# Moving the last two fused-weight products into the first score phase, with a new PSUM bank choice and one lowered wait

A Trainium2 kernel in raw Bass, reviewed for correctness before it was run.

## The reference

~~~python
import numpy as np
import jax
import jax.numpy as jnp
def _softmax(x, axis=-1):
    return jax.nn.softmax(x, axis=axis)
def _gelu(x):
    return jax.nn.gelu(x, approximate=True)
def _silu(x):
    return jax.nn.silu(x)
def _sigmoid(x):
    return jax.nn.sigmoid(x)
def _layernorm(x, axis=-1, eps=1e-05):
    m = jnp.mean(x, axis=axis, keepdims=True)
    v = jnp.var(x, axis=axis, keepdims=True)
    return (x - m) / jnp.sqrt(v + eps)
def _scatter_add(tgt, idx, src, axis=0):
    return tgt.at[idx].add(src)
def _segment_sum(src, seg, n):
    return jax.ops.segment_sum(src, seg, n)
kernel_name = 'mk_adaln_attn_ffn_d1_seqx_r8_3f3c92'
def setup_inputs(seed: int=0):
    np.random.seed(seed)
    _w = jnp.asarray
    def _rec_inputs():
        import jax
        import jax.numpy as jnp
        _rk = jax.random.key(seed)
        x = -0.000125 + 0.9999 * jax.random.normal(jax.random.fold_in(_rk, 1), (8, 128, 512), jnp.float32)
        _lenS = 128 - jax.random.randint(jax.random.fold_in(_rk, 7), (8,), 0, max(1, 128 // 4) + 1, jnp.int32)
        _lenS2 = 128 - jax.random.randint(jax.random.fold_in(_rk, 8), (8,), 0, max(1, 128 // 4) + 1, jnp.int32)
        itok_B_3_7 = jax.random.randint(jax.random.fold_in(_rk, 11), (8,), 3, 8, jnp.int32)
        itok_B_0_2 = jax.random.randint(jax.random.fold_in(_rk, 12), (8,), 0, 3, jnp.int32)
        return (x, itok_B_3_7, itok_B_0_2)
    x, itok_B_3_7, itok_B_0_2 = _rec_inputs()
    def _L0_cond_setup():
        import jax, jax.numpy as jnp
        import numpy as np
        MAX_LORAS, OUT, IN = (8, 512, 512)
        B, S = (4, 256)
        key = jax.random.key(seed)
        k1, k2, k3 = jax.random.split(key, 3)
        x = jax.random.normal(k1, (B, S, IN), dtype=jnp.float32)
        weight = jax.random.normal(k2, (MAX_LORAS, OUT, IN), dtype=jnp.float32) * 0.02
        adapter_ids = jax.random.randint(k3, (B,), 0, MAX_LORAS, dtype=jnp.int32)
        return {'x': x, 'weight': weight, 'adapter_ids': adapter_ids}
    _L0_cond_all = _L0_cond_setup()
    _L0_cond_in = {k: v for k, v in _L0_cond_all.items() if k in ('weight',)}
    del _L0_cond_all
    def _L0_attn_setup():
        import jax, jax.numpy as jnp
        import numpy as np
        D_IN = 512
        D_OUT = 512
        HEADS = 32
        KV_GROUPS = 8
        HEAD_DIM = D_OUT // HEADS
        GROUP_SIZE = HEADS // KV_GROUPS
        CONTEXT_LEN = 512
        ROPE_BASE = 10000.0
        BATCH, TOKENS = (1, 256)
        def _rope_tables(context_length, head_dim, theta_base):
            inv_freq = 1.0 / theta_base ** (np.arange(0, head_dim, 2)[:head_dim // 2].astype(np.float32) / head_dim)
            pos = np.arange(context_length, dtype=np.float32)
            angles = pos[:, None] * inv_freq[None, :]
            angles = np.concatenate([angles, angles], axis=1)
            return (jnp.asarray(np.cos(angles), jnp.float32), jnp.asarray(np.sin(angles), jnp.float32))
        def _apply_rope(x, cos, sin):
            hd = x.shape[-1]
            x1, x2 = (x[..., :hd // 2], x[..., hd // 2:])
            rotated = jnp.concatenate([-x2, x1], axis=-1)
            return x * cos + rotated * sin
        key = jax.random.key(seed)
        kx, kq, kk, kv, ko = jax.random.split(key, 5)
        s = 0.02
        x = jax.random.normal(kx, (BATCH, TOKENS, D_IN), jnp.float32)
        Wq = jax.random.normal(kq, (D_IN, D_OUT), jnp.float32) * s
        Wk = jax.random.normal(kk, (D_IN, KV_GROUPS * HEAD_DIM), jnp.float32) * s
        Wv = jax.random.normal(kv, (D_IN, KV_GROUPS * HEAD_DIM), jnp.float32) * s
        Wo = jax.random.normal(ko, (D_OUT, D_OUT), jnp.float32) * s
        cos, sin = _rope_tables(CONTEXT_LEN, HEAD_DIM, ROPE_BASE)
        return {'x': x, 'Wq': Wq, 'Wk': Wk, 'Wv': Wv, 'Wo': Wo, 'cos': cos, 'sin': sin}
    _L0_attn_all = _L0_attn_setup()
    _L0_attn_in = {k: v for k, v in _L0_attn_all.items() if k in ('Wq', 'Wk', 'Wv', 'Wo', 'cos', 'sin')}
    del _L0_attn_all
    def _L0_cond2_setup():
        import jax, jax.numpy as jnp
        import numpy as np
        B, S, D_IN, D_OUT = (4, 256, 512, 512)
        R, NUM_LABELERS = (32, 5)
        LORA_SCALING = 16 / 32
        key = jax.random.key(seed)
        k1, k2, k3, k4, k5 = jax.random.split(key, 5)
        x = jax.random.normal(k1, (B, S, D_IN), dtype=jnp.float32)
        labeler_index = jax.random.randint(k2, (B,), 0, NUM_LABELERS, dtype=jnp.int64)
        W = jax.random.normal(k3, (D_OUT, D_IN), dtype=jnp.float32) * 0.02
        lora_A = jax.random.normal(k4, (NUM_LABELERS, D_IN, R), dtype=jnp.float32) * 0.02
        lora_B_w = jax.random.normal(k5, (D_OUT, R), dtype=jnp.float32) * 0.02
        return {'x': x, 'labeler_index': labeler_index, 'W': W, 'lora_A': lora_A, 'lora_B_w': lora_B_w}
    _L0_cond2_all = _L0_cond2_setup()
    _L0_cond2_in = {k: v for k, v in _L0_cond2_all.items() if k in ('W', 'lora_A', 'lora_B_w')}
    del _L0_cond2_all
    def _L0_ffn_setup():
        import jax, jax.numpy as jnp
        import numpy as np
        NUM_EXPERTS = 8
        TOP_K = 2
        RANK = 16
        LORA_ALPHA = 32
        SCALING = LORA_ALPHA / RANK
        key = jax.random.key(seed)
        ks = jax.random.split(key, 6)
        B, S, D_IN, D_OUT = (4, 256, 512, 512)
        x = jax.random.normal(ks[0], (B, S, D_IN), dtype=jnp.float32)
        W_base = jax.random.normal(ks[1], (D_OUT, D_IN), dtype=jnp.float32) * 0.02
        b_base = jax.random.normal(ks[2], (D_OUT,), dtype=jnp.float32) * 0.02
        W_router = jax.random.normal(ks[3], (NUM_EXPERTS, D_IN), dtype=jnp.float32) * 0.02
        A = jax.random.normal(ks[4], (NUM_EXPERTS, RANK, D_IN), dtype=jnp.float32) * 0.02
        Bm = jax.random.normal(ks[5], (D_OUT, RANK), dtype=jnp.float32) * 0.02
        Bm = jnp.broadcast_to(Bm, (NUM_EXPERTS, D_OUT, RANK)) * jnp.arange(1, NUM_EXPERTS + 1, dtype=jnp.float32)[:, None, None] * 0.2
        return {'x': x, 'W_base': W_base, 'b_base': b_base, 'W_router': W_router, 'A': A, 'B': Bm}
    _L0_ffn_all = _L0_ffn_setup()
    _L0_ffn_in = {k: v for k, v in _L0_ffn_all.items() if k in ('W_base', 'b_base', 'W_router', 'A', 'B')}
    del _L0_ffn_all
    return {'x': x, 'itok_B_3_7': itok_B_3_7, 'itok_B_0_2': itok_B_0_2, 'L0_cond_weight': _L0_cond_in['weight'], 'L0_attn_Wq': _L0_attn_in['Wq'], 'L0_attn_Wk': _L0_attn_in['Wk'], 'L0_attn_Wv': _L0_attn_in['Wv'], 'L0_attn_Wo': _L0_attn_in['Wo'], 'L0_attn_cos': _L0_attn_in['cos'], 'L0_attn_sin': _L0_attn_in['sin'], 'L0_cond2_W': _L0_cond2_in['W'], 'L0_cond2_lora_A': _L0_cond2_in['lora_A'], 'L0_cond2_lora_B_w': _L0_cond2_in['lora_B_w'], 'L0_ffn_W_base': _L0_ffn_in['W_base'], 'L0_ffn_b_base': _L0_ffn_in['b_base'], 'L0_ffn_W_router': _L0_ffn_in['W_router'], 'L0_ffn_A': _L0_ffn_in['A'], 'L0_ffn_B': _L0_ffn_in['B']}
def reference(x, itok_B_3_7, itok_B_0_2, L0_cond_weight, L0_attn_Wq, L0_attn_Wk, L0_attn_Wv, L0_attn_Wo, L0_attn_cos, L0_attn_sin, L0_cond2_W, L0_cond2_lora_A, L0_cond2_lora_B_w, L0_ffn_W_base, L0_ffn_b_base, L0_ffn_W_router, L0_ffn_A, L0_ffn_B):
    import jax
    import jax.numpy as jnp
    def _L0_cond_ref(x, weight, adapter_ids):
        import jax, jax.numpy as jnp
        import numpy as np
        MAX_LORAS, OUT, IN = (8, 512, 512)
        B, S = (4, 256)
        w = weight[adapter_ids]
        return jnp.einsum('bsi,boi->bso', x, w)
    def _L0_attn_ref(x, Wq, Wk, Wv, Wo, cos, sin):
        import jax, jax.numpy as jnp
        import numpy as np
        D_IN = 512
        D_OUT = 512
        HEADS = 32
        KV_GROUPS = 8
        HEAD_DIM = D_OUT // HEADS
        GROUP_SIZE = HEADS // KV_GROUPS
        CONTEXT_LEN = 512
        ROPE_BASE = 10000.0
        BATCH, TOKENS = (1, 256)
        def _rope_tables(context_length, head_dim, theta_base):
            inv_freq = 1.0 / theta_base ** (np.arange(0, head_dim, 2)[:head_dim // 2].astype(np.float32) / head_dim)
            pos = np.arange(context_length, dtype=np.float32)
            angles = pos[:, None] * inv_freq[None, :]
            angles = np.concatenate([angles, angles], axis=1)
            return (jnp.asarray(np.cos(angles), jnp.float32), jnp.asarray(np.sin(angles), jnp.float32))
        def _apply_rope(x, cos, sin):
            hd = x.shape[-1]
            x1, x2 = (x[..., :hd // 2], x[..., hd // 2:])
            rotated = jnp.concatenate([-x2, x1], axis=-1)
            return x * cos + rotated * sin
        B, T, _ = x.shape
        q = (x @ Wq).reshape(B, T, HEADS, HEAD_DIM).transpose(0, 2, 1, 3)
        k = (x @ Wk).reshape(B, T, KV_GROUPS, HEAD_DIM).transpose(0, 2, 1, 3)
        v = (x @ Wv).reshape(B, T, KV_GROUPS, HEAD_DIM).transpose(0, 2, 1, 3)
        cos_t, sin_t = (cos[:T], sin[:T])
        q = _apply_rope(q, cos_t, sin_t)
        k = _apply_rope(k, cos_t, sin_t)
        qg = q.reshape(B, KV_GROUPS, GROUP_SIZE, T, HEAD_DIM)
        scores = jnp.einsum('bgptd,bgsd->bgpts', qg, k)
        causal = jnp.triu(jnp.ones((T, T), bool), k=1)
        scores = jnp.where(causal, -jnp.inf, scores)
        weights = jax.nn.softmax(scores / jnp.sqrt(jnp.float32(HEAD_DIM)), axis=-1)
        ctx = jnp.einsum('bgpts,bgsd->bgptd', weights, v)
        ctx = ctx.reshape(B, HEADS, T, HEAD_DIM).transpose(0, 2, 1, 3).reshape(B, T, D_OUT)
        return ctx @ Wo
    def _L0_cond2_ref(x, labeler_index, W, lora_A, lora_B_w):
        import jax, jax.numpy as jnp
        import numpy as np
        B, S, D_IN, D_OUT = (4, 256, 512, 512)
        R, NUM_LABELERS = (32, 5)
        LORA_SCALING = 16 / 32
        base = jnp.einsum('bsi,oi->bso', x, W)
        labelers_A = lora_A[labeler_index]
        low = jnp.einsum('bsi,bir->bsr', x, labelers_A)
        delta = jnp.einsum('bsr,or->bso', low, lora_B_w) * LORA_SCALING
        return base + delta
    def _L0_ffn_ref(x, W_base, b_base, W_router, A, B):
        import jax, jax.numpy as jnp
        import numpy as np
        NUM_EXPERTS = 8
        TOP_K = 2
        RANK = 16
        LORA_ALPHA = 32
        SCALING = LORA_ALPHA / RANK
        bs, seq, d_in = x.shape
        T = bs * seq
        xf = x.reshape(T, d_in)
        base = xf @ W_base.T + b_base
        logits = xf @ W_router.T
        rw, sel = jax.lax.top_k(logits, TOP_K)
        rw = jax.nn.softmax(rw, axis=-1)
        onehot = jax.nn.one_hot(sel, NUM_EXPERTS, dtype=rw.dtype)
        w = jnp.einsum('tk,tke->te', rw, onehot)
        h = jnp.einsum('td,erd->ter', xf, A)
        lora = jnp.einsum('ter,te,eor->to', h, w, B) * SCALING
        return (base + lora).reshape(bs, seq, -1)
    x = x + _L0_attn_ref(_L0_cond_ref(x, L0_cond_weight, itok_B_3_7), L0_attn_Wq, L0_attn_Wk, L0_attn_Wv, L0_attn_Wo, L0_attn_cos, L0_attn_sin)
    x = x + _L0_ffn_ref(_L0_cond2_ref(x, itok_B_0_2, L0_cond2_W, L0_cond2_lora_A, L0_cond2_lora_B_w), L0_ffn_W_base, L0_ffn_b_base, L0_ffn_W_router, L0_ffn_A, L0_ffn_B)
    return x
_drawn_inputs = setup_inputs
def setup_inputs(seed=0):
    import zlib
    import numpy as np
    out = dict(_drawn_inputs(seed))
    spreads = {}
    factors = {'L0_cond_weight': 2.94,
     'L0_attn_Wq': 8.0,
     'L0_attn_Wk': 8.0,
     'L0_attn_Wv': 2.905,
     'L0_attn_Wo': 2.96,
     'L0_attn_cos': 8.0,
     'L0_attn_sin': 8.0,
     'L0_cond2_lora_A': 4.674,
     'L0_cond2_lora_B_w': 4.578,
     'L0_ffn_b_base': 2.905,
     'L0_ffn_W_router': 2.757}
    for name, (base, spread) in spreads.items():
        noise = np.random.default_rng([zlib.crc32(name.encode()), seed]).standard_normal(out[name].shape)
        drawn = base * np.exp(spread * noise) if base else spread * noise
        out[name] = jnp.asarray(drawn.astype(out[name].dtype))
    for name, factor in factors.items():
        out[name] = (out[name] * factor).astype(out[name].dtype)
    return out
~~~

## The kernel before

This version passed the check below.

Parts that the change does not touch are left out, as marked.

~~~python
from contextlib import ExitStack
import concourse.bass as bass
from concourse import mybir
ALU = mybir.AluOpType
ACT = mybir.ActivationFunctionType
AX_X = mybir.AxisListType.X
AX_XY = mybir.AxisListType.XY
F32 = mybir.dt.float32
F32R = mybir.dt.float32r
U32 = mybir.dt.uint32
I32 = mybir.dt.int32
BF16 = mybir.dt.bfloat16
P = 128
MASKED = -3.0e38
def build_program(nc, x, x_t, cond_ids, lora_ids, cond_w_t, w_q, w_kv, w_o, cos, sin, w2, lora_a, lora_b,
                  base_t, base_bias, router_t, experts_a_t, experts_b, out):
    BATCH, T, D = x.shape
    assert T == P
    KT = D // P
    HD = cos.shape[1]
    KV = w_kv.shape[1] // 2
    GROUPS = KV // HD
    PER = D // KV
    HEADS = GROUPS * PER
    PAIRS = GROUPS // 2
    TILE = 2 * HD
    assert KV == P and TILE == 32 and PAIRS == 4 and PER == 4
    EXPERTS = router_t.shape[1]
    RANK = experts_a_t.shape[1] // EXPERTS
    LR = lora_a.shape[2]
    GATES = EXPERTS + EXPERTS * RANK
    NCOND, NLORA = cond_w_t.shape[0], lora_a.shape[0]
    QK = D + KV
    QKV = D + 2 * KV
    FFN = GATES + D
    HALF = FFN // 2
    LEFT = D - HALF
    SCORE_SCALE = float(HD) ** -0.5
    LORA_SCALE = 16 / 32
    MOE_SCALE = 32 / 16
    with ExitStack() as ctx:
        def sb(name, shape, dt=F32):
            return ctx.enter_context(nc.sbuf_tensor(name, shape, dt))
        def sem(name):
            return ctx.enter_context(nc.semaphore(name))
        assert P // LR == 4
        LOW_X, LOW_B, LOW_A = 1, 2, 3
# ... lines 48 to 52 left out
        bank = [ctx.enter_context(nc.psum_tensor(f"bank{i}", [P, 512], F32)) for i in range(8)]
        s_ps = bank[0:4]
        c_ps, d_ps, x_ps, y_ps = bank[4:8]
        SIDE = slice(D - P, D)
        qkv_w = pair("qkv_w", [P, KT, QKV])
# ... lines 58 to 71 left out
        w2_w = Pair(*(late[:, n * KT * D:(n + 1) * KT * D].rearrange("p (k n) -> p k n", k=KT) for n in range(2)))
        split = lambda n: late[:, n * D:(n + 1) * D].rearrange("p (k n) -> p k n", k=KT)
        ctx_t = Pair(split(0), split(1))
        x1_t = Pair(split(2), split(3))
# ... lines 76 to 132 left out
        hidden = sb("hidden", [P, EXPERTS * RANK])
        out_sb = sb("out_sb", [P, D])
        ids_in, tables_in, bias_in = sem("ids_in"), sem("tables_in"), sem("bias_in")
        cond_in, xt_in, x_in, a_in = sem("cond_in"), sem("xt_in"), sem("x_in"), sem("a_in")
        qkv_in = [sem(f"qkv_in{k}") for k in range(KT)]
        cond_first_in = [sem(f"cond_first_in{k}") for k in range(KT)]
        w2_in = [sem(f"w2_in{k}") for k in range(KT)]
        base_in = [sem(f"base_in{k}") for k in range(KT)]
        o_in, ffn_in, b_in, lb_in = sem("o_in"), sem("ffn_in"), sem("b_in"), sem("lb_in")
        out_free = sem("out_free")
        zeroed, tables_made, owns_made, sin_signed = (sem("zeroed"), sem("tables_made"), sem("owns_made"),
                                                      sem("sin_signed"))
        qkv_hi, o_hi, w2_hi, ffn_hi, b_hi = sem("qkv_hi"), sem("o_hi"), sem("w2_hi"), sem("ffn_hi"), sem("b_hi")
        qkv_lo, o_lo, w2_lo, ffn_lo, b_lo = sem("qkv_lo"), sem("o_lo"), sem("w2_lo"), sem("ffn_lo"), sem("b_lo")
        lb_hi, lb_lo, fused, fused_hi, fused_lo = (sem("lb_hi"), sem("lb_lo"), sem("fused"), sem("fused_hi"),
                                                   sem("fused_lo"))
        cond_hi, cond_lo, cond_lo_first, xt_hi, xt_lo = (sem("cond_hi"), sem("cond_lo"), sem("cond_lo_first"),
                                                         sem("xt_hi"), sem("xt_lo"))
        a_hi, a_lo = sem("a_hi"), sem("a_lo")
        c_done, c_copied, ct_done, ct_hi, ct_lo = (sem("c_done"), sem("c_copied"), sem("ct_done"), sem("ct_hi"),
                                                   sem("ct_lo"))
        q_done, kv_done, rope_q, rope_k, qk_ready, v_ready = (sem("q_done"), sem("kv_done"), sem("rope_q"),
                                                              sem("rope_k"), sem("qk_ready"), sem("v_ready"))
        qkt_done, q_hi, q_lo, k_hi, k_lo = sem("qkt_done"), sem("q_hi"), sem("q_lo"), sem("k_hi"), sem("k_lo")
        scored, maxed, max_split, max_t, max_spread = (sem("scored"), sem("maxed"), sem("max_split"), sem("max_t"),
                                                       sem("max_spread"))
        scored_t, exped, ctx_done = sem("scored_t"), sem("exped"), sem("ctx_done")
        ctx_turned, inverted, ctx_scaled, ctx_normed, ctx_hi, ctx_lo = (
            sem("ctx_turned"), sem("inverted"), sem("ctx_scaled"), sem("ctx_normed"), sem("ctx_hi"), sem("ctx_lo"))
        attn_done, x1_ready, x1b_ready = sem("attn_done"), sem("x1_ready"), sem("x1b_ready")
        x1t_done, x1t_hi, x1t_lo = sem("x1t_done"), sem("x1t_hi"), sem("x1t_lo")
        low_done, low_hi, low_lo = sem("low_done"), sem("low_hi"), sem("low_lo")
        base_done = sem("base_done")
        gates_done, gating, top_exped, x_base_added, hidden_ready = (
            sem("gates_done"), sem("gating"), sem("top_exped"), sem("x_base_added"), sem("hidden_ready"))
        ht_done, ht_hi, ht_lo, ffn_done, out_ready = (sem("ht_done"), sem("ht_hi"), sem("ht_lo"), sem("ffn_done"),
                                                      sem("out_ready"))
        FUSED = 2 * (KT + 1)
        ctx_ps = lambda r, e: ((c_ps, s_ps[0]) if r == LAST else (y_ps, c_ps) if r == LAST - 1 else (c_ps, d_ps))[e]
        attn_ps = lambda r: s_ps[1] if r == LAST else y_ps if r == LAST - 1 else x_ps
        max_ps = lambda t: d_ps if t == LAST else c_ps
        left_ps = lambda r: s_ps[2] if r == LAST else c_ps
        base_ps = lambda r: s_ps[0] if r == LAST else c_ps
        right_ps = lambda r: s_ps[3] if r == LAST else x_ps
        fused_cols = (slice(0, HALF), slice(HALF, FFN))
        fused_ps = lambda n: (x_ps, c_ps)[n % 2][:, 0:HALF]
        four_times = lambda t: t[:, :, :].unsqueeze(2).broadcast_to([P, KT, P // LR, LR])
        f32 = lambda ap: ap.bitcast(F32)
        flat = lambda t: t[:, :, :].rearrange("p a b -> p (a b)")
        ROUNDS = range(1, BATCH - 1)
        LAST = BATCH - 1
        batch = lambda b: 0 <= b < BATCH
        tile_rows = lambda j: slice(j * TILE, (j + 1) * TILE)
        block = ctx.enter_context(nc.Block())
        @block.sync
        def _(sp):
            def load_condition(g):
                n = sp.value_load(ids[0:1, g:g + 1], min_val=0, max_val=NCOND - 1)
                if g == 1:
                    sp.wait_ge(cond_lo_first, KT)
                else:
                    sp.wait_ge(cond_lo, KT * (g - 1))
                sp.wait_ge(xt_lo, g)
                sp.dma_start(cond_raw[:, :, :],
                             cond_w_t[bass.ds(n, 1), :, :].rearrange("a (k p) o -> p (a k) o", p=P)
                             ).then_inc(cond_in, 16)
                sp.dma_start(xt_raw[:, :, :], x_t[g:g + 1, :, :].rearrange("a (k p) s -> p (a k) s", p=P)
                             ).then_inc(xt_in, 16)
            def load_batch(b):
                n = sp.value_load(ids[0:1, b + BATCH:b + BATCH + 1], min_val=0, max_val=NLORA - 1)
                if b > 0:
                    sp.wait_ge(a_lo, b)
                sp.dma_start(a_raw[:, :, :], lora_a[bass.ds(n, 1), :, :].rearrange("a (k p) r -> p (a k) r", p=P)
                             ).then_inc(a_in, 16)
                if b > 0:
                    sp.wait_ge(x1_ready, b)
                sp.dma_start(x_nat[:, :], x[b:b + 1, :, :].rearrange("a s d -> s (a d)")).then_inc(x_in, 16)
            def store(q):
                sp.wait_ge(out_ready, q + 1)
                sp.dma_start(out[q:q + 1, :, :].rearrange("a s d -> s (a d)"), out_sb[:, :]).then_inc(out_free, 16)
            stage_qkv = stage_a[:, :].rearrange("p (k n) -> p k n", k=KT)
            stage_ffn = stage_d[:, :].rearrange("p (k n) -> p k n", k=KT)
            def first_loads():
                sp.dma_start(ids[0:1, 0:BATCH], cond_ids.rearrange("(a n) -> a n", a=1)).then_inc(ids_in, 16)
                sp.dma_start(ids[0:1, BATCH:2 * BATCH], lora_ids.rearrange("(a n) -> a n", a=1)).then_inc(ids_in, 16)
                sp.dma_start(xt_raw[:, :, :], x_t[0:1, :, :].rearrange("a (k p) s -> p (a k) s", p=P)
                             ).then_inc(xt_in, 16)
                sp.dma_start(lora_b_raw[:, :, :], lora_b.rearrange("(k p) r -> p k r", p=P)).then_inc(lb_in, 16)
                for src, at in ((router_t, 0), (experts_a_t, EXPERTS)):
                    sp.dma_start(stage_ffn[:, :, at:at + src.shape[1]], src.rearrange("(k p) n -> p k n", p=P)
                                 ).then_inc(ffn_in, 16)
# ... lines 224 to 248 left out
            for t in ROUNDS:
                f, q, g = t + 1, t - 2, t + 2
                if batch(f) and batch(g):
                    load_condition(g)
                if batch(q):
# ... lines 254 to 262 left out
        def _(pool):
# ... lines 264 to 323 left out
            for t in ROUNDS:
                f, r, g = t + 1, t - 1, t + 2
                prep = batch(f) and batch(g)
                if t == 1:
                    split_output()
# ... lines 329 to 347 left out
        def _(act):
# ... lines 349 to 353 left out
            def split_condition(g, ks):
                for k in ks:
                    if g == 0:
                        act.wait_ge(cond_first_in[k], 16)
                    else:
                        act.wait_ge(cond_in, 16 * g)
                    copy(cond_w.hi[:, k, :], cond_raw[:, k, :]).then_inc(cond_hi, 1)
# ... lines 361 to 369 left out
            def split_ffn(k):
                act.wait_ge(ffn_in, 32)
                act.wait_ge(base_in[k], 16)
                copy(ffn_w.hi[:, k, :], stage_d[:, k * FFN:(k + 1) * FFN]).then_inc(ffn_hi, 1)
            def split_fused(n):
                act.wait_ge(fused, n + 1)
                to = lora_g[:, fused_cols[n % 2]] if n < 2 else fused_w.hi[:, n // 2 - 1, fused_cols[n % 2]]
                copy(to, fused_ps(n)).then_inc(fused_hi, 1)
            def split_output():
                act.wait_ge(o_in, 16)
# ... lines 380 to 423 left out
                copy(flat(q_t[f % 2].hi), y_ps[:, :], SCORE_SCALE).then_inc(q_hi, 1)
            def exp_scores(t, e):
                if t == 0:
                    act.wait_ge((qkv_lo, ffn_lo)[e], KT)
                if t > 0:
                    act.wait_ge(ctx_done, 2 * t - 1 + e)
                for j in range(PAIRS):
                    act.wait_ge(scored_t, 8 * t + PAIRS * e + j + 1)
                    nc.scalar.activation(probs_t[e][j], s_ps[j][:, :], ACT.Exp).then_inc(exped, 1)
            def split_x1(r):
                act.wait_ge(x1t_done, r + 1)
                copy(flat(x1_t.hi), attn_ps(r)[:, :]).then_inc(x1t_hi, 1)
            def split_low(r):
                act.wait_ge(low_done, r + 1)
                copy(low_t, d_ps[:, 0:P], LORA_SCALE).then_inc(low_hi, 1)
            split_xt(0)
            split_rank()
            split_condition(0, range(KT))
            split_ffn(0)
            split_ffn(1)
            split_ffn(2)
            copy_c(0)
            split_ffn(3)
            split_c(0)
            for k in range(KT):
                split_second(k)
            split_fused(0)
            split_qkv(0)
            split_qkv(1)
            split_fused(1)
            split_qkv(2)
            split_qkv(3)
            split_fused(2)
            split_fused(3)
            split_condition(1, range(2))
            copy_v(0)
            split_condition(1, range(2, KT))
            split_fused(4)
            split_xt(1)
            split_fused(5)
            split_qk(0)
            split_fused(6)
            copy_c(1)
            split_fused(7)
            split_c(1)
            split_fused(8)
            split_condition(2, range(KT))
            split_xt(2)
            split_fused(9)
            copy_v(1)
            spread_maxima(0)
            exp_scores(0, 0)
            split_qk(1)
            exp_scores(0, 1)
            split_a(0)
            split_output()
            for t in ROUNDS:
                f, r, q, g = t + 1, t - 1, t - 2, t + 2
                prep = batch(f) and batch(g)
                if batch(q):
                    exp_top(q)
                if batch(f):
                    copy_c(f)
                if batch(q):
                    split_hidden(q)
                if batch(f):
                    split_c(f)
                if prep:
                    split_condition(g, range(KT))
                    split_xt(g)
                if batch(f):
                    copy_v(f)
                if batch(t):
                    spread_maxima(t)
                if batch(r):
                    split_context(r)
                if batch(t):
                    exp_scores(t, 0)
                if batch(f):
                    split_qk(f)
                if batch(r):
                    split_x1(r)
                if batch(t):
                    exp_scores(t, 1)
                if batch(r):
                    split_low(r)
                if batch(t):
                    split_a(t)
            exp_top(LAST - 2)
            spread_maxima(LAST)
            split_context(LAST - 1)
            exp_scores(LAST, 0)
            split_hidden(LAST - 2)
            exp_scores(LAST, 1)
            split_x1(LAST - 1)
            split_low(LAST - 1)
            split_context(LAST)
            split_a(LAST)
            exp_top(LAST - 1)
            split_hidden(LAST - 1)
# ... lines 524 to 528 left out
        def _(dve):
# ... lines 530 to 563 left out
            def split_ffn(k):
                dve.wait_ge(ffn_hi, k + 1)
                low_of(ffn_w.lo[:, k, :], stage_d[:, k * FFN:(k + 1) * FFN], ffn_w.hi[:, k, :]).then_inc(ffn_lo, 1)
            def split_fused(n):
                dve.wait_ge(fused_hi, n + 1)
                cols = fused_cols[n % 2]
                if n < 2:
                    rows = slice(LOW_B * LR, (LOW_B + 1) * LR)
                    low_of(lora_g[rows, cols], fused_ps(n)[rows, :], lora_g[rows, cols]).then_inc(fused_lo, 1)
                else:
                    low_of(fused_w.lo[:, n // 2 - 1, cols], fused_ps(n), fused_w.hi[:, n // 2 - 1, cols]
                           ).then_inc(fused_lo, 1)
            def split_experts():
                dve.wait_ge(b_hi, 1)
                low_of(moe_b.lo, stage_c[:, :], moe_b.hi).then_inc(b_lo, 1)
            def maxima(t, p):
                dve.wait_ge(scored, PER * t + (2 if p < 2 else PER))
                if t > 0 or p > 1:
                    dve.wait_ge(maxed, HEADS * t + 2 * PAIRS * (p - 1))
# ... lines 583 to 624 left out
            def rotate(f, src, at, n):
                half = HD // 2
                head = lambda tile, at: tile[:, at:at + n * HD].rearrange("s (h d) -> s h d", d=HD)
                tab = lambda tile, lo, w: tile[:, lo:lo + w].unsqueeze(1).broadcast_to([P, n, w])
                nc.vector.tensor_tensor(head(rope_a, at), head(src, 0), tab(rope_cos, 0, HD), ALU.mult)
                for to, frm in ((0, half), (half, 0)):
# ... lines 631 to 634 left out
            def rotate_q(f):
                dve.wait_ge(q_done, f + 1)
                if f == 0:
                    dve.wait_ge(sin_signed, 1)
                else:
                    dve.wait_ge(qkt_done, f)
                rotate(f, y_ps, 0, D // HD).then_inc(rope_q, 1)
            def rotate_k(f):
                dve.wait_ge(v_ready, 2 * (f + 1))
                if f == 0:
                    dve.wait_ge(sin_signed, 1)
                else:
                    dve.wait_ge(qkt_done, f)
                rotate(f, d_ps, D, GROUPS).then_inc(rope_k, 1)
# ... lines 649 to 686 left out
            def add_x_base(q):
                dve.wait_ge(x1b_ready, q + 1)
                nc.vector.tensor_tensor(x1_bias[:, 0:LEFT], base_ps(q)[:, GATES:HALF], x1_bias[:, 0:LEFT], ALU.add
                                        ).then_inc(x_base_added, 1)
            def gate_hidden(q):
# ... lines 692 to 707 left out
                dve.wait_ge(hidden_ready, n + 5)
                nc.vector.tensor_tensor(hidden[:, :].rearrange("s (e n) -> s e n", n=RANK),
                                        gates[:, EXPERTS:GATES].rearrange("s (e n) -> s e n", n=RANK),
                                        gate[:, :].unsqueeze(2).broadcast_to([P, EXPERTS, RANK]), ALU.mult
                                        ).then_inc(hidden_ready, 1)
            def split_hidden(q):
                dve.wait_ge(ht_hi, q + 1)
                low_of(hidden_t.lo, d_ps[:, SIDE], hidden_t.hi).then_inc(ht_lo, 1)
            def add_out(q):
                dve.wait_ge(ffn_done, q + 1)
                dve.wait_ge(x_base_added, q + 1)
                dve.wait_ge(out_free, 16 * (q + 1))
                nc.vector.tensor_tensor(out_sb[:, LEFT:], right_ps(q)[:, 0:HALF], x1_bias[:, LEFT:], ALU.add)
                nc.vector.tensor_tensor(out_sb[:, 0:LEFT], right_ps(q)[:, HALF:D], x1_bias[:, 0:LEFT], ALU.add
                                        ).then_inc(out_ready, 1)
            owns()
            for k in range(KT):
                split_condition(k)
            split_rank()
            for k in range(KT):
                split_ffn(k)
            split_c(0)
            for k in range(KT):
                split_second(k)
            split_fused(0)
            split_qkv(0)
            split_qkv(1)
            split_fused(1)
            split_qkv(2)
            split_qkv(3)
            sign_sin()
            split_fused(2)
            split_fused(3)
            rotate_k(0)
            rotate_q(0)
            split_fused(4)
            split_fused(5)
            split_k(0)
            split_q(0)
            split_fused(6)
            dve.wait_ge(tables_made, 2)
            maxima(0, 0)
            maxima(0, 1)
            split_fused(7)
            split_c(1)
            split_fused(8)
            maxima(0, 2)
            maxima(0, 3)
            split_maxima(0)
            split_fused(9)
            rotate_k(1)
            rotate_q(1)
            split_k(1)
            split_q(1)
            split_experts()
            for t in ROUNDS:
                f, r, q = t + 1, t - 1, t - 2
                if batch(q):
                    choose_experts(q)
                    add_x_base(q)
                if batch(t):
                    maxima(t, 0)
                if batch(q):
                    gate_hidden(q)
                if batch(t):
                    maxima(t, 1)
                if batch(q):
                    split_hidden(q)
                if batch(r):
                    turn_context(r, 0)
                if batch(f):
                    split_c(f)
                if batch(r):
                    scale_context(r, 0)
                if batch(t):
                    maxima(t, 2)
                if batch(r):
                    turn_context(r, 1)
                if batch(t):
                    maxima(t, 3)
                if batch(t):
                    split_maxima(t)
                if batch(r):
                    scale_context(r, 1)
                    turn_back(r)
                if batch(q):
                    add_out(q)
                if batch(f):
                    rotate_k(f)
                    rotate_q(f)
                if batch(r):
                    split_context(r)
                if batch(r):
                    add_x(r)
                if batch(f):
                    split_k(f)
                if batch(r):
                    split_x1(r)
                if batch(f):
                    split_q(f)
# ... lines 808 to 836 left out
            gate_hidden(LAST - 1)
            add_x(LAST)
            split_hidden(LAST - 1)
            split_x1(LAST)
            add_out(LAST - 1)
            split_low(LAST)
            choose_experts(LAST)
            gate_hidden(LAST)
            dve.wait_ge(base_done, 1)
            add_x_base(LAST)
            split_hidden(LAST)
            add_out(LAST)
        @block.tensor
        def _(pe):
            def with_high(out, lhs, rhs, cols):
                for k in range(KT):
                    nc.tensor.matmul(out, lhs.hi[:, k, :], rhs.hi[:, k, cols], start=(k == 0), stop=False)
                    nc.tensor.matmul(out, lhs.hi[:, k, :], rhs.lo[:, k, cols], start=False, stop=False)
            def with_low(out, lhs, rhs, cols, last=True):
                for k in range(KT):
                    mm = nc.tensor.matmul(out, lhs.lo[:, k, :], rhs.hi[:, k, cols], start=False,
                                          stop=(last and k == KT - 1))
                return mm
            def transposes(out, tile):
                for k in range(KT):
                    mm = nc.tensor.transpose(out[:, k * P:(k + 1) * P], tile[:, k * P:(k + 1) * P], ident[:, :])
                return mm
            passes = lambda a, b: ((a.hi, b.hi), (a.hi, b.lo), (a.lo, b.hi))
            def score(t, p):
                if p == 0:
                    pe.wait_ge(k_lo, 2 * (t + 1))
                    pe.wait_ge(q_lo, t + 1)
                    if t > 0:
                        pe.wait_ge(exped, 8 * t)
                elif p == 2:
                    pe.wait_ge(maxed, HEADS * t + HEADS // 2)
                at = (p % 2) * 2 * P
                for n, (query, key) in enumerate(passes(q_t[t % 2], k_pad[t % 2])):
                    for j in range(PAIRS):
                        mm = nc.tensor.matmul(s_ps[j][:, at:at + 2 * P], query[tile_rows(j), p, :],
                                              key[tile_rows(j), :, :], start=(n == 0), stop=(n == 2))
                mm.then_inc(scored, 1)
            def transpose_maxima(t):
                pe.wait_ge(max_split, 2 * (t + 1))
                if t == 0:
                    pe.wait_ge(fused_lo, 10)
                if 0 < t < LAST:
                    pe.wait_ge(ctx_turned, 2 * t - 1)
                nc.tensor.transpose(max_ps(t)[:, SIDE], max_cols[:, :, :, :].rearrange("t j i h -> t (j i h)"), ident[:, :]
                                    ).then_inc(max_t, 1)
            def score_t(t, e):
                if e == 0:
                    pe.wait_ge(maxed, HEADS * (t + 1))
                    if t == 0:
                        pe.wait_ge(owns_made, 7)
                for j in range(PAIRS):
                    if e == 1:
                        pe.wait_ge(exped, 8 * t + j + 1)
                    for b in range(PAIRS):
                        nc.tensor.matmul(s_ps[j][tile_rows(b), :], ident_b[tile_rows(j), tile_rows(j)],
                                         later_b[tile_rows(j), b, :].unsqueeze(1).broadcast_to([TILE, PER, P]),
                                         start=True, stop=False)
                for key, query in passes(k_pad[t % 2], q_t[t % 2]):
                    for j in range(PAIRS):
                        nc.tensor.matmul(s_ps[j][:, :], key[tile_rows(j), e, :], query[tile_rows(j), :, :],
                                         start=False, stop=False)
                if e == 0:
                    pe.wait_ge(max_spread, t + 1)
                for j in range(PAIRS):
                    nc.tensor.matmul(s_ps[j][:, :], pick_max[e][tile_rows(j), :], max_rows[tile_rows(j), :, :],
                                     start=False, stop=True).then_inc(scored_t, 1)
            def context(r, e):
                if e == 0:
                    pe.wait_ge(v_ready, 2 * (r + 1))
                    if r == LAST:
                        pe.wait_ge(ctx_turned, 2 * r)
                    elif r == LAST - 1:
                        pe.wait_ge(q_lo, BATCH)
                    elif r > 0:
                        pe.wait_ge(x_base_added, r)
                elif r == LAST - 1:
                    pe.wait_ge(x_base_added, r)
                elif 0 < r < LAST:
                    pe.wait_ge(ht_lo, r)
                    pe.wait_ge(low_lo, r)
                for j in range(PAIRS):
                    pe.wait_ge(exped, 8 * r + PAIRS * e + j + 1)
                    mm = nc.tensor.matmul(ctx_ps(r, e)[tile_rows(j), :], v_ones[r % 2][e][:, j, :, :], probs_t[e][j],
                                          start=True, stop=True)
                mm.then_inc(ctx_done, 1)
            def condition(f):
# ... lines 928 to 931 left out
                for k in range(KT):
                    if f == 0:
                        pe.wait_ge(cond_lo_first, k + 1)
                    else:
                        pe.wait_ge(cond_lo, KT * (f - 1) + k + 1)
                    nc.tensor.matmul(y_ps[:, :], xt.hi[:, k, :], cond_w.hi[:, k, :], start=(k == 0), stop=False)
# ... lines 938 to 976 left out
            def project_low(r):
# ... lines 978 to 985 left out
                for k in range(KT):
                    for rows in (x1_t.hi, x1_t.lo):
                        mm = nc.tensor.matmul(d_ps[:, 0:P], lora_aw[:, k, :, :].rearrange("p a r -> p (a r)"),
                                              rows[:, k, :], start=(k == 0 and rows is x1_t.hi),
                                              stop=(k == KT - 1 and rows is x1_t.lo))
                mm.then_inc(low_done, 1)
            def project_ffn(r, n, to, part=slice(0, HALF)):
                cols = slice(n * HALF + part.start, n * HALF + part.stop)
                if r == 0:
                    pe.wait_ge(fused_lo, FUSED)
                if n == 1 and r == LAST - 1:
                    pe.wait_ge(out_ready, r)
                if n == 0 and r == LAST - 1:
                    pe.wait_ge(ctx_turned, 2 * r + 3)
                with_high(to[:, part], x1_t, fused_w, cols)
# ... lines 1001 to 1008 left out
            def finish_ffn(q):
                pe.wait_ge(b_lo, 1)
                pe.wait_ge(ht_hi, q + 1)
                for to, cols, first in ((right_ps(q)[:, 0:HALF], slice(LEFT, D), False),
                                        (right_ps(q)[:, HALF:D], slice(0, LEFT), True)):
                    nc.tensor.matmul(to, hidden_t.hi, moe_b.hi[:, cols], start=first, stop=False)
                    nc.tensor.matmul(to, hidden_t.hi, moe_b.lo[:, cols], start=False, stop=False)
                    if not first:
                        pe.wait_ge(ht_lo, q + 1)
                    mm = nc.tensor.matmul(to, hidden_t.lo, moe_b.hi[:, cols], start=False, stop=True)
                mm.then_inc(ffn_done, 1)
            def fuse(n):
                if n == 0:
                    pe.wait_ge(lb_lo, 1)
                if n == 2:
                    pe.wait_ge(w2_lo, KT)
                if n >= 2:
                    pe.wait_ge(fused_lo, n - 1)
                cols = fused_cols[n % 2]
                for k in range(KT):
                    if n == 0:
                        pe.wait_ge(ffn_lo, k + 1)
                    if n < 2:
                        hi, lo = (w[:, k, :, :].rearrange("p a r -> p (a r)") for w in (lora_bw.hi, lora_bw.lo))
                    else:
                        rows = slice((n // 2 - 1) * P, n // 2 * P)
                        hi, lo = w2_w.hi[:, k, rows], w2_w.lo[:, k, rows]
                    nc.tensor.matmul(fused_ps(n), hi, ffn_w.hi[:, k, cols], start=(k == 0), stop=False)
                    nc.tensor.matmul(fused_ps(n), hi, ffn_w.lo[:, k, cols], start=False, stop=False)
                    mm = nc.tensor.matmul(fused_ps(n), lo, ffn_w.hi[:, k, cols], start=False, stop=(k == KT - 1))
                mm.then_inc(fused, 1)
            def keep_busy(n):
                for _ in range(n):
                    nc.tensor.matmul(d_ps[:, 0:D - P], ident_b[:, :], later_b[:, 0:PAIRS - 1, :], start=True, stop=True)
            condition(0)
            transpose_c(0)
            fuse(0)
            fuse(1)
            fuse(2)
            fuse(3)
            project_q(0)
            project_kv(0)
            fuse(4)
            fuse(5)
            transpose_qk(0)
            fuse(6)
            score(0, 0)
            score(0, 1)
            condition(1)
            fuse(7)
            transpose_c(1)
            score(0, 2)
            score(0, 3)
            fuse(8)
            project_q(1)
            project_kv(1)
            fuse(9)
            transpose_maxima(0)
            score_t(0, 0)
            transpose_qk(1)
            score_t(0, 1)
            score(1, 0)
            score(1, 1)
            for t in ROUNDS:
                f, r, q = t + 1, t - 1, t - 2
                if batch(f):
                    condition(f)
                if batch(r):
                    if t == 1:
                        pe.wait_ge(fused_lo, FUSED)
                    context(r, 0)
                if batch(q):
                    transpose_hidden(q)
                if batch(f):
                    transpose_c(f)
                if batch(t):
                    score(t, 2)
                    score(t, 3)
                if batch(q):
                    finish_ffn(q)
                if batch(r):
                    context(r, 1)
                if batch(f):
                    project_q(f)
                if batch(f):
                    project_kv(f)
                if batch(t):
                    transpose_maxima(t)
                    score_t(t, 0)
                if batch(r):
                    project_out(r)
                if batch(f):
                    transpose_qk(f)
                if batch(r):
                    transpose_x1(r)
                if batch(t):
                    score_t(t, 1)
                if batch(r):
                    project_low(r)
                    project_ffn(r, 0, left_ps(r)).then_inc(gates_done, 1)
                if batch(f):
                    score(f, 0)
                    score(f, 1)
                if batch(r) and f < LAST:
                    project_ffn(r, 1, right_ps(r))
            context(LAST - 1, 0)
            context(LAST - 1, 1)
# ... lines 1116 to 1139 left out
            project_ffn(LAST, 0, left_ps(LAST), slice(0, GATES)).then_inc(gates_done, 1)
            project_ffn(LAST, 0, base_ps(LAST), slice(GATES, HALF)).then_inc(base_done, 1)
            project_ffn(LAST, 1, right_ps(LAST))
            transpose_hidden(LAST)
            finish_ffn(LAST)
def kernel(x, itok_B_3_7, itok_B_0_2, L0_cond_weight, L0_attn_Wq, L0_attn_Wk, L0_attn_Wv, L0_attn_Wo, L0_attn_cos,
# ... lines 1146 to 1152 left out
    D = a["x"].shape[2]
    HD = a["L0_attn_cos"].shape[1]
    KV = a["L0_attn_Wk"].shape[1]
    GROUPS, PER = KV // HD, D // KV
# ... lines 1157 to 1178 left out
    aps = {n: nc.dram_tensor(n, v.shape, mybir.dt.from_np(v.dtype), kind="ExternalInput").ap()
           for n, v in arrays.items()}
    out = nc.dram_tensor("out", a["x"].shape, F32, kind="ExternalOutput").ap()
# ... lines 1182 to 1185 left out
~~~

## The change

The change takes the last column-block pair of the fused weight product, `fuse(8)` and `fuse(9)`, off the path to the first transposed scores and places them around `score_t(0, 1)`. There the tensor engine would otherwise wait for exponentials. Both products now use `x_ps`, so `c_ps` is free sooner for the transposed maxima, and `transpose_maxima(0)` waits for only eight finished splits. The ACT and DVE splits move to matching places in their own programs.

~~~diff
--- before.py
+++ after.py
@@ -174,9 +174,9 @@
         left_ps = lambda r: s_ps[2] if r == LAST else c_ps
         base_ps = lambda r: s_ps[0] if r == LAST else c_ps
         right_ps = lambda r: s_ps[3] if r == LAST else x_ps
         fused_cols = (slice(0, HALF), slice(HALF, FFN))
-        fused_ps = lambda n: (x_ps, c_ps)[n % 2][:, 0:HALF]
+        fused_ps = lambda n: (c_ps if n % 2 and n < 8 else x_ps)[:, 0:HALF]
         four_times = lambda t: t[:, :, :].unsqueeze(2).broadcast_to([P, KT, P // LR, LR])
         f32 = lambda ap: ap.bitcast(F32)
         flat = lambda t: t[:, :, :].rearrange("p a b -> p (a b)")
         ROUNDS = range(1, BATCH - 1)
@@ -465,17 +465,17 @@
             split_fused(6)
             copy_c(1)
             split_fused(7)
             split_c(1)
-            split_fused(8)
             split_condition(2, range(KT))
             split_xt(2)
-            split_fused(9)
             copy_v(1)
             spread_maxima(0)
             exp_scores(0, 0)
             split_qk(1)
+            split_fused(8)
             exp_scores(0, 1)
+            split_fused(9)
             split_a(0)
             split_output()
             for t in ROUNDS:
                 f, r, q, g = t + 1, t - 1, t - 2, t + 2
@@ -749,17 +749,17 @@
             maxima(0, 0)
             maxima(0, 1)
             split_fused(7)
             split_c(1)
-            split_fused(8)
             maxima(0, 2)
             maxima(0, 3)
             split_maxima(0)
-            split_fused(9)
             rotate_k(1)
             rotate_q(1)
             split_k(1)
             split_q(1)
+            split_fused(8)
+            split_fused(9)
             split_experts()
             for t in ROUNDS:
                 f, r, q = t + 1, t - 1, t - 2
                 if batch(q):
@@ -878,9 +878,9 @@
                 mm.then_inc(scored, 1)
             def transpose_maxima(t):
                 pe.wait_ge(max_split, 2 * (t + 1))
                 if t == 0:
-                    pe.wait_ge(fused_lo, 10)
+                    pe.wait_ge(fused_lo, 8)
                 if 0 < t < LAST:
                     pe.wait_ge(ctx_turned, 2 * t - 1)
                 nc.tensor.transpose(max_ps(t)[:, SIDE], max_cols[:, :, :, :].rearrange("t j i h -> t (j i h)"), ident[:, :]
                                     ).then_inc(max_t, 1)
@@ -1058,16 +1058,16 @@
             fuse(7)
             transpose_c(1)
             score(0, 2)
             score(0, 3)
-            fuse(8)
             project_q(1)
             project_kv(1)
-            fuse(9)
             transpose_maxima(0)
             score_t(0, 0)
             transpose_qk(1)
+            fuse(8)
             score_t(0, 1)
+            fuse(9)
             score(1, 0)
             score(1, 1)
             for t in ROUNDS:
                 f, r, q = t + 1, t - 1, t - 2
~~~

## The check

The check is the build for the chip, then a run in the instruction-level simulator with its race detector on. The run must end, and the outputs must be finite and agree with the reference within bounds. The ways it can end:

A. it passes
B. a data race: two accesses to the same memory (SBUF, PSUM or DRAM) that nothing orders, a PSUM bank conflict among them
C. a semaphore race: a wait that different increments can meet, or an increment or clear that is not ordered with a wait and can change what the wait sees
D. deadlock or hang: instructions wait on each other for ever, whether the build finds the cycle, the simulator stops, or the run times out
E. NaN or inf turns up in an output or on the way
F. wrong values: finite, but they differ from the reference by more than the check allows
G. a read of memory that was never written or still holds another tile's data, or an access out of bounds
H. the build refuses the kernel: no space, an operand or instruction that the hardware rules do not allow, or a check of the builder such as low-precision accumulation
I. the chip stops the program with an error

## The review, before the run

**Banks, before and after.** The old `fused_ps` alternated `x_ps` and `c_ps`. The wait in `fuse`, `pe.wait_ge(fused_lo, n - 1)`, fits that alternation. Value n-1 means splits 0 to n-2 are finished, and split n-2 was the last reader of the bank that product n overwrites. The new lambda gives `x_ps` for n = 8 and also for n = 9. The wait in `fuse` is unchanged.

**`fuse(8)`.** It waits for `fused_lo >= 7`, so split 6, the previous reader of `x_ps`, is done. Safe.

**`fuse(9)`, the place that deserves least trust.**
- It overwrites `x_ps[:, 0:HALF]` (HALF = 324) with `start=True`.
- That range holds product 8. ACT reads it in `copy(to, fused_ps(n))`. DVE then reads it in `low_of(fused_w.lo[...], fused_ps(n), ...)`, which brings `fused_lo` to 9.
- The wait is for 8, which split 7 already supplies. Split 7 read `c_ps`. A wait for 9 would be needed.

**Could another edge order them?**
- Between `fuse(8)` and `fuse(9)` PE runs only `score_t(0, 1)`, whose waits are `exped >= 1..4`.
- Those four increments come from `exp_scores(0, 0)`. On ACT that precedes `split_qk(1)` and `split_fused(8)`, so they say nothing about the copy of product 8.
- `score(1, 0)` waits for `exped >= 8`, which does follow that copy on ACT, but PE reaches it only after `fuse(9)`.
- `fused` runs from PE to ACT and `fused_hi` from ACT to DVE. Neither comes back to PE.

So both the ACT read and the DVE read of product 8 are unordered against the matmuls of `fuse(9)`, in the same bank and the same quadrants. The many matmuls of `score_t(0, 1)` probably let the reads finish first in practice, so the numbers could come out right. Timing is not an ordering, however, and a race detector should report it. The Trainium skill's PSUM page makes overlapping accesses by two engines to one bank and quadrant a collision error, not a stall.

**`c_ps`.** `transpose_maxima(0)` writes `max_ps(0)[:, SIDE]`. The last fused product there is now n = 7, and `fused_lo >= 8` means its DVE read is done. The lowered count is right. `context(0, 0)` enters `c_ps` after `fused_lo >= FUSED` (10). Safe.

**Later use of `x_ps`.** `project_out(0)` follows that same wait for 10 on PE. Safe.

**Deadlock.**
- PE `fuse(8)` follows `transpose_qk(1)`. ACT reaches split 8 after `split_qk(1)`, and DVE after `split_q(1)`.
- `exp_scores(0, 1)` needs `score_t(0, 1)`, which needs only `exped` 4.
- `fuse(9)` needs `fused_lo` 8, already supplied.
- `score(1, 0)` needs `exped` 8 and the lows of q and k for batch 1. All of these precede split 9 on ACT and DVE.

No cycle is visible.

**Counts.** `fused`, `fused_hi` and `fused_lo` still reach 10, in increasing n on every engine, each from one engine. The waits n+1 match.

**Operands and reuse.** Both products still read `w2_w` and `ffn_w`. `ctx_t` and `x1_t` share `late` with `w2_w`, but they are written downstream of `context(0, 0)`, which follows the wait for 10. `exp_scores(0, 0)` is no longer behind all ten splits. Its own guard at `t == 0` is `qkv_lo`, and the omitted allocations leave a small doubt about its aliases.

**Shapes, dtypes, numerics.** Column slices and the three-pass accumulation are unchanged. 324 fp32 columns fit one bank.

Chances: A 6%, B 86%, C 1%, D 2%, E 0.5%, F 3%, G 0.5%, H 0.5%, I 0.5%.

Forecast: B

## The result

The version failed with a data race.

~~~text
PsumBankConflict: PSUM bank conflict (core 0): PE WRITE(bank6) and the earlier Activation READ(bank6) both use PSUM bank 6, partitions 0-31, and nothing orders them: the earlier instruction is Activation instruction #59 and engine PE is only synchronized with Activation instructions through #55. Two engines may not access one 2048-byte PSUM bank within the same 32-partition quadrant at the same time, reads included and whether or not their bytes overlap (here partitions 0-127 on Activation and 0-127 on PE): the bank is one single-ported RAM per partition and the hardware does not arbitrate. On trn2 the NEFF runs to completion and NRT reports TRAINIUM_NC_ERROR_TYPE_PSUM_COLLISION (NRT_EXEC_COMPLETED_WITH_ERR, code 1004), a colliding read can return corrupted data and a colliding Activation or DVE write is mostly dropped; measured for every pairing of a PE write, an Activation read or write and a DVE read or write in one block, clean across quadrants and across banks. Order the two with a semaphore wait, or put them on different banks. (neuron-cc's scheduler fences such pairs, in a pass concourse does not run; Tile serializes the accesses to each PSUM bank.)
Prior Instruction I-685 : ACT Activation wait:S[fused]>=9 out=[dt.float32r@fused_w_hi_set+1944:[[2592, 128], [1, 324]]] in=[dt.float32@bank6_set:[[512, 128], [1, 324]], 0, 1, 0] func=ActivationFunctionType.Copy  update:S[fused_hi]++1
Current Instruction I-2532 :  PE Matmult wait:S[fused_lo]>=8 out=[dt.float32@bank6_set:[[512, 128], [1, 324]]] in=[dt.float32r@shared_set+324:[[5184, 128], [1, 324]], dt.float32r@late_set+384:[[4096, 128], [1, 128]]] start_tensor_calc=True stop_tensor_calc=False tile_size=(128, 128) tile_position=(0, 0) 
~~~

## The repair

A later version passed the same check. Against the failing version:

~~~diff
--- before.py
+++ after.py
@@ -1017,19 +1017,19 @@
                         pe.wait_ge(ht_lo, q + 1)
                     mm = nc.tensor.matmul(to, hidden_t.lo, moe_b.hi[:, cols], start=False, stop=True)
                 mm.then_inc(ffn_done, 1)
             def fuse(n):
                 if n == 0:
                     pe.wait_ge(lb_lo, 1)
                 if n == 2:
                     pe.wait_ge(w2_lo, KT)
                 if n >= 2:
-                    pe.wait_ge(fused_lo, n - 1)
+                    pe.wait_ge(fused_lo, n - 1 if n < FUSED - 1 else n)
                 cols = fused_cols[n % 2]
                 for k in range(KT):
                     if n == 0:
                         pe.wait_ge(ffn_lo, k + 1)
                     if n < 2:
                         hi, lo = (w[:, k, :, :].rearrange("p a r -> p (a r)") for w in (lora_bw.hi, lora_bw.lo))
                     else:
                         rows = slice((n // 2 - 1) * P, n // 2 * P)
                         hi, lo = w2_w.hi[:, k, rows], w2_w.lo[:, k, rows]
~~~

## Why

Two lines together make the fault, one changed and one left alone. The change rewrote the bank choice as `fused_ps = lambda n: (c_ps if n % 2 and n < 8 else x_ps)[:, 0:HALF]`. Products 8 and 9 now both land in `x_ps`. The wait inside `fuse` stayed `pe.wait_ge(fused_lo, n - 1)`.

That wait fits two alternating banks. Each finished `split_fused` on DVE raises `fused_lo` by one, so the value n - 1 means that splits 0 to n - 2 are done. With alternation, split n - 2 was the last reader of the bank that product n overwrites. For product 9 the wait is 8, and split 7 supplies the eighth increment. Split 7 read `c_ps`. The last reader of `x_ps` is now split 8, which brings `fused_lo` to 9.

The message matches this. `x_ps` is the third of `bank[4:8]`, hence bank6. The Activation copy waits for `fused` at 9, which is `n + 1` for n = 8. It writes at offset 1944, which is 3 × 648: block `n // 2 - 1` = 3 of FFN = 136 + 512 columns. The PE instruction waits for `fused_lo` at 8 and starts at column 324, which is HALF, with weight columns from 384 = 3 × 128. That is the first matmul of `fuse(9)`.

No other edge helps. On PE the code order is `fuse(8)`, `score_t(0, 1)`, `fuse(9)`. The waits of `score_t(0, 1)` are `exped` 1 to 4, which come from `exp_scores(0, 0)`. On ACT that call stands before `split_qk(1)` and `split_fused(8)`. So PE knows ACT only up to the exponentials. The tool says PE is synchronised through #55, while the copy is #59. Three instructions between them would fit `split_qk(1)`, but most of its lines are left out, so that count is an inference.

The DVE read in `split_fused(8)`, through `low_of`, is unordered in the same way by the same code. The message printed names only the ACT read.

The repair is one line: `pe.wait_ge(fused_lo, n - 1 if n < FUSED - 1 else n)`. FUSED is 2 × (4 + 1) = 10, so only n = 9 changes, from 8 to 9. The ninth increment comes after DVE's read of product 8. DVE's split 8 itself waits for `fused_hi` at 9, which follows ACT's copy. One wait therefore orders both readers before the overwrite. This cures the race and does not merely silence the check. The repaired version passed.

The new wait closes no cycle. On PE, `fuse(8)` stands before `score_t(0, 1)` and `fuse(9)`. Split 8 needs `fused` at 9, which `fuse(8)` gives. On ACT, split 8 stands before `exp_scores(0, 1)`. On DVE it stands after `split_q(1)`.

The repair leaves alone the lowered `pe.wait_ge(fused_lo, 8)` in `transpose_maxima` and the moved split calls. The lowered wait stands before `fuse(8)` on PE and could not have ordered these reads. The place of `split_fused(8)` after `exp_scores(0, 0)` on ACT is why the `exped` waits do not cover ACT's copy.

The evidence does not settle whether the accesses overlapped in time, nor whether the values would have come out wrong.

## On a chip

It could do harm on a chip. By the Trainium skill's PSUM page, a TensorE write that meets a ScalarE or VectorE read in one bank and quadrant is not arbitrated: the run ends with status 1004 and the read mostly returns wrong data. If `fuse(9)` ran wholly before a late read, the code shows that the first 324 columns of block 3 of `fused_w` would silently be computed from product 9's values, in the high or low part that was read late; whether the timing brings either about is shown by nothing here.

## The review in hindsight

The review was right in letter and in place. The deciding step was to set the new bank choice against the unchanged wait: "The wait is for 8, which split 7 already supplies. Split 7 read `c_ps`. A wait for 9 would be needed." It then looked for another edge and found that the `exped` waits of `score_t(0, 1)` end with `exp_scores(0, 0)`, before `split_fused(8)` on ACT. The tool reported exactly that read, and the repair uses exactly that 9.

One sentence is loose. That the matmuls of `score_t(0, 1)` "probably let the reads finish first" rests on no timing worked out; the forecast did not depend on it.

## What to carry to other kernels

When a change alters which bank an iteration uses, work out again what every reuse wait means. A wait of the form n - 1 carries the two-bank alternation inside it, and two neighbouring products in one bank need a wait that is one higher. For each overwrite, name the last reader of that bank on every engine, and find an increment that comes after that read has completed. Waits on other semaphores in between count only if their increments are ordered after the read's completion, on its own engine or through a chain of waits.
